# A change to a kernel

A Trainium2 kernel in raw Bass. Each change is traced through the code before it is run; then its result is given, and at the end why.

## The inputs

From the reference program:

~~~python
kernel_name = 'mk_gnn_ffn_d2_gnn_r16_1f936d'
~~~

The reference program's inputs, by name, type and shape:

~~~text
x: float32 [625, 512]
src: int32 [20000]
dst: int32 [20000]
L0_gnn_W_conv: float32 [512, 128]
L0_gnn_b_conv: float32 [128]
L0_gnn_W_lin: float32 [128, 512]
L0_gnn_b_lin: float32 [512]
L0_ffn_Wa: float32 [3, 160, 160]
L0_ffn_ba: float32 [3, 160]
L0_ffn_Ws: float32 [3, 160, 160]
L0_ffn_bs: float32 [3, 160]
L1_gnn_W: float32 [3, 512, 512]
L1_gnn_b: float32 [3, 512]
L1_ffn_Wr: float32 [15, 512]
L1_ffn_br: float32 [15]
L1_ffn_W1: float32 [16, 512, 2048]
L1_ffn_b1: float32 [16, 2048]
L1_ffn_W2: float32 [16, 2048, 512]
L1_ffn_b2: float32 [16, 512]
~~~

## The kernel

This version passes the check below. Parts that the changes do not touch are left out, as marked.

~~~python
from contextlib import ExitStack
import numpy as np
import concourse.bass as bass
from concourse import mybir
F32 = mybir.dt.float32
BF16 = mybir.dt.bfloat16
F16 = mybir.dt.float16
I32 = mybir.dt.int32
U32 = mybir.dt.uint32
ALU = mybir.AluOpType
ACT = mybir.ActivationFunctionType
AX = mybir.AxisListType
N_NODES, DIM, N_EDGES = 625, 512, 20000
NCH = 5
NC = N_NODES // NCH
KD = DIM // 128
HALF = (N_NODES + 1) // 2
NPAD = 2 * HALF
HALVES = ((0, HALF), (HALF, N_NODES))
EPS = 1e-5
RING = 4
GROUP = RING * NC
EG = N_EDGES // GROUP
LAST = NC + 2
SW = NPAD + 2
DW = NC + 1
ACT_D = 3
GE = 160
GM, GT = 128, GE - 128
CASES = 4
NT = CASES + 1
NF = 5
RESULT = 100
FCOLS = 108
CHANGED = 162
NE, HID = 16, 2048
MH = HID // 128
SA, SB_ = 64, 32
ROWS = SA + SB_
FIXED = 4
LARGE = 10
MORE = (N_NODES - 1) // SA
MAX_PAIRS = NE // 2 + -(-MORE // 2)
TAB = 2 * MAX_PAIRS
ROUND = 12582912.0
EMPTY = 8192.0
def build(nc, x, src, dst, Wconv, bconv, Wlin, blin, Wa, ba, Ws, bs, Wg, bg, Wr, br, W1, b1, W2, b2, out):
    ctx = ExitStack()
    with ctx:
        ctx.enter_context(nc.allow_non_contiguous_dma(reason="small bias columns"))
        def sb(name, shape, dt=F32):
            return ctx.enter_context(nc.sbuf_tensor(name, shape, dt))
        def sem(name):
            return ctx.enter_context(nc.semaphore(name))
        w1_sb = [sb(f"w1_{b}", [128, KD, HID]) for b in range(2)]
        w2_sb = [sb(f"w2_{b}", [128, MH, DIM]) for b in range(2)]
        xs = sb("xs", [128, NCH, DIM])
        xn = sb("xn", [128, NCH, DIM])
        XT = sb("XT", [128, 4 * NPAD])
        H = sb("H", [128, NCH * DIM])
        FB = sb("FB", [128, 4 * NPAD])
        C = sb("C", [128, NCH, NPAD])
        G = sb("G", [128, KD * DIM])
# ... lines 64 to 89 left out
        P = ctx.enter_context(nc.psum_tensor("P", [128, 8, 512], F32))
        x_dram = nc.dram_tensor("normed_rows", [N_NODES, DIM], F32, kind="Internal").ap()
        step_i = XT[:, 0:NCH * DW].bitcast(I32)
        step_at = G[:, 640:640 + NCH * DW // 2].bitcast(F16).rearrange("p (t n) -> p t n", t=NCH)
        step16 = G[:, 960:960 + DW // 2].bitcast(BF16)
        unstep = H[:, 2392:2392 + NC]
        disr = [H[0:NC, 1512 + b * DW:1512 + (b + 1) * DW] for b in range(2)]
        S = H[:, 0:RING * SW // 2].bitcast(BF16).rearrange("p (r n) -> p r n", r=RING)
        D = H[:, RING * SW // 2:RING * (SW + DW) // 2].bitcast(BF16).rearrange("p (r n) -> p r n", r=RING)
        assert RING * (SW + DW) // 2 <= 1512
        loops = G[:, 0:NCH * NC].bitcast(BF16)
        ident16 = loops[0:NC, GROUP:GROUP + NC]
# ... lines 102 to 107 left out
        blin_b = H[:, 640:640 + DIM]
        ct = [FB[0:DW, b * 628:b * 628 + GROUP + LAST] for b in range(2)]
        XTn = XT[:, :].rearrange("p (k n) -> p k n", k=KD)
        Hn = H[:, :].rearrange("p (c n) -> p c n", c=NCH)
# ... lines 112 to 123 left out
        def ffn_features(layer, t):
            if t < CASES:
                return (FB if layer else XT)[:, t * N_NODES:(t + 1) * N_NODES]
            return H[:, layer * N_NODES:(layer + 1) * N_NODES]
        def ffn_group(g):
            layer, h, t = g // (2 * NT), g // NT % 2, g % NT
            return (layer, t) + HALVES[h]
# ... lines 131 to 139 left out
        y_sb = [xs[:, NCH - 1, b * 256:(b + 1) * 256] for b in range(2)]
        y_sbB = H[:, 2176:2304]
        sel = XT[:, 2048:2048 + NCH * SA].rearrange("p (c s) -> p c s", c=NCH)
        x_row = xn[:, NCH - 1, 0:256]
        x_rowB = xn[0:2 * SB_, NCH - 1, 256:512]
        w2_two = XT[:, 0:HID].rearrange("p (m n) -> p m n", m=4)
        maps = C[:, :, :].rearrange("p c n -> p (c n)")[:, HID:NCH * NPAD]
        in_tile, tok_tile = (maps[:, i * 140:i * 140 + (TAB + 2) * NCH].rearrange("p (t c) -> p t c", c=NCH) for i in range(2))
        slots = maps[:, 280:280 + NCH * SA].rearrange("p (c s) -> p c s", c=NCH)
        slotsB = maps[:, 600:600 + NCH * SB_].rearrange("p (c s) -> p c s", c=NCH)
        rows_f = maps[:, 760:760 + 3 * (TAB + 2)].rearrange("p (a t) -> p a t", a=3)
        rows_i = maps[:, 850:850 + 3 * (TAB + 2)].bitcast(I32).rearrange("p (a t) -> p a t", a=3)
        row_in, row_inB, row_outB, *row_out = (maps[:, 940 + i:941 + i].bitcast(I32) for i in range(5))
        row_inB = row_inB[0:2 * SB_, :]
        row_one = maps[:, 945:946].bitcast(I32)
        row_one_f = maps[:, 946:947]
        half_ofB = maps[:, 950:951]
        spos = maps[:, 955:955 + NCH]
        b1_nat = H[0:2 * NE, 0:HID // 2]
        b1T = FB[:, 1536:1536 + NE * (MH + 1)].rearrange("p (e m) -> p e m", e=NE)
        b1T_flat = FB[:, 1536:1536 + NE * (MH + 1)]
        bT = [FB[:, 1824 + b * (MH + 1):1824 + (b + 1) * (MH + 1)] for b in range(2)]
        w1_two = [G[:, 0:HID]] + [a[:, :, :].rearrange("p c n -> p (c n)")[:, 0:HID] for a in (C, xs, xn)]
        b2_rows = FB[:, 1900:1900 + DIM]
        part, half_of, quarter_of, part_t = (small[:, 756 + i:757 + i] for i in range(4))
        token = small[:, 721:721 + NCH]
        def sv(at, *dims):
            n = int(np.prod(dims))
            v = small[:, at:at + n]
            names = " ".join(f"d{i}" for i in range(len(dims)))
            if len(dims) > 1:
                v = v.rearrange(f"p ({names}) -> p {names}", **{f"d{i}": d for i, d in enumerate(dims)})
            return v
        leaf = sv(150, NCH, NE)
        keys = sv(716, NCH)
        oh16 = small[:, 230:230 + NCH * NE // 2].bitcast(BF16).rearrange("p (c e) -> p c e", e=NE)
        s_edges, s_x, s_wconv, s_blin, s_cols = (sem(n) for n in ("edges_in", "x_in", "wconv_in", "blin_in", "cols_in"))
        s_wlin, s_ffnw, s_win, s_gw, s_bg2 = (sem(n) for n in ("wlin_in", "ffnw_in", "win_in", "gnnw_in", "bg2_in"))
        s_w1 = [[sem(f"w1_in{b}_{j}") for j in range(2)] for b in range(2)]
        s_w2_two = sem("w2_in_tile2_quarter")
        s_w1_two, s_w2_end, s_w1q = sem("w1_in_tiles2_5"), sem("w2_in_end"), sem("tile0_w1_block_used")
        s_w2 = [[sem(f"w2_in{b}_{h}") for h in range(2)] for b in range(2)]
        s_iota, s_ident, s_rev, s_ones, s_loops, s_winz = (sem(n) for n in
            ("iota_ready", "ident_ready", "rev_ready", "ones_ready", "loops_ready", "win_cleared"))
        s_pool = sem("pool_chain")
        s_wz = sem("ffn_weights_cleared")
        s_dve = sem("dve_chain")
        s_var, s_std, s_ln = sem("var_ready"), sem("std_ready"), sem("layernorm_ready")
        s_tp, s_tpc = sem("transposed"), sem("transposed_copied")
        s_h0, s_h0c = sem("h0_ready"), sem("h0_copied")
        s_onehot, s_used, s_dhot = ([sem(f"{name}{t}") for t in range(NCH)] for name in ("onehot_ready", "onehot_used", "target_steps_ready"))
        s_er, s_mm, s_ecol, s_mmrow, s_range = (sem(n) for n in ("edge_floats", "group_min_max", "edge_columns", "min_max_rows", "ranges_ready"))
        s_stepi, s_unstep = sem("step_places"), sem("unstep_ready")
        s_blk, s_ahead = sem("block_counted"), sem("feature_columns_ready")
        s_cast = sem("edge_columns_copied")
        s_sq, s_deg, s_ct, s_turned, s_A = (sem(n) for n in
            ("sqrt_degree_ready", "degree_ready", "block_copied", "block_turned", "adjacency_ready"))
        s_agg0, s_agg0c, s_lin, s_x1 = sem("agg0_ready"), sem("agg0_copied"), sem("lin_ready"), sem("x1_ready")
        s_feat, s_fT, s_fTc, s_wmid, s_wmidc = (sem(n) for n in ("feat_ready", "featT", "featT_copied", "wmid_T", "wmid_copied"))
        s_fm, s_fd, s_fa, s_y3 = sem("ffn_mm"), sem("ffn_dve_copied"), sem("ffn_act_copied"), sem("ffn_out_ready")
        s_fz = sem("features_cleared")
        s_sel, s_selx, s_row1, s_idx1 = (sem(n) for n in ("tile0_selector_ready", "tile1_selector_ready", "tile1_tokens", "tile1_rows_known"))
        s_y3c, s_wint = sem("ffn_out_copied"), sem("win_tail_copied")
        s_xsum = sem("x1_plus_norm")
        s_gh, s_ghc, s_ga, s_gac, s_x3 = (sem(n) for n in ("gnn_h", "gnn_h_copied", "gnn_agg", "gnn_agg_copied", "x3_ready"))
        s_lg, s_oh, s_rank, s_table = (sem(n) for n in ("logits", "onehot16", "ranks", "table_ready"))
        s_wrz, s_fold, s_lgT, s_lgc = (sem(n) for n in ("router_cleared", "fold_ready", "logits_by_feature", "logits_copied"))
        s_b2, s_b1, s_b1T, s_b1Tc = (sem(n) for n in
            ("b2_in", "b1_in", "b1_transposed", "b1_copied"))
        s_b2z, s_xst, s_ost, s_slots, s_rows, s_idx = (sem(n) for n in
            ("b2_cleared", "normed_stored", "x3_stored", "slots_ready", "slot_rows", "row_numbers"))
        s_xr, s_xrB, s_rowB = sem("tile_rows_in"), sem("more_rows_in"), sem("more_cleared")
        s_yst, s_ystB = [sem(f"tile_out_stored{b}") for b in range(2)], sem("more_out_stored")
        s_ycpB, s_rin, s_held, s_yfree = sem("more_out_copied"), sem("row_numbers_picked"), sem("gpsimd_held"), sem("tile_out_free")
        s_xrow, s_xrowc = sem("tile0_rows"), sem("tile0_rows_copied")
        s_xT, s_xTc = sem("tile_transposed"), sem("tile_copied")
        s_h, s_hc, s_hT, s_gelu, s_l2 = (sem(n) for n in ("hidden_bank", "hidden_copied", "hidden_transposed", "gelu_done", "expert_out"))
        s_bTc, s_ycp, s_w1u = sem("tile_bias_copied"), sem("y_copied"), sem("w1_rows_used")
        s_xTB, s_xTBc, s_hB, s_hBc, s_hTB, s_geluB = (sem(n) for n in ("more_transposed",
            "more_copied", "more_hidden", "more_hidden_copied", "more_hidden_transposed", "more_gelu"))
        block = ctx.enter_context(nc.Block())
        ALL_CHUNKS = ((0, NCH),)
        LAST_CHUNKS = ((0, 3), (3, 4), (4, 5))
        def rows16(n):
            return ((0, n // 16 * 16), (n // 16 * 16, n))
        n_ffnw = [0]
        @block.sync
        def _(sp):
# ... lines 228 to 265 left out
            for b in range(2):
# ... lines 267 to 269 left out
                for h in range(2):
                    sp.dma_start(w2_sb[b][:, 8 * h:8 * h + 8, :],
                                 W2[b, h * HID // 2:(h + 1) * HID // 2, :].rearrange("(p m) n -> p m n", p=128)).then_inc(s_w2[b][h], 16)
            sp.wait_ge(s_blk, NCH)
# ... lines 274 to 284 left out
            def w1_block(e, k):
                j, r = k // 2, k % 2
                return W1[e, j * 256:(j + 1) * 256, :].rearrange("(p r) n -> p r n", r=2)[:, r, :]
            def first_of_two(k):
                sp.dma_start(w1_two[k], w1_block(2, k)).then_inc(s_w1_two, 16)
            first_of_two(0)
            sp.wait_ge(s_b2z, 1)
# ... lines 292 to 309 left out
            for k in range(KD):
                if k < KD - 1:
                    sp.wait_ge(s_w1q, k + 1)
                else:
                    sp.wait_ge(s_h, 2)
                sp.dma_start(w1_sb[0][:, k, :], w1_block(3, k)).then_inc(s_w1[0][k // 2], 16)
            sp.wait_ge(s_table, 1)
            load_end = sp.value_load(npairs_t[0:1, 1:2], min_val=NE // 2 - 2, max_val=MAX_PAIRS - 2)
            def expert(i):
                return sp.value_load(tab[0:1, bass.ds(i, 1)], min_val=0, max_val=NE - 1)
            e = expert(4)
            for k in range(KD):
                j, r = k // 2, k % 2
                if k < KD - 1:
                    sp.wait_ge(s_w1q, KD - 1 + k + 1)
                else:
                    sp.wait_ge(s_h, 4)
                sp.dma_start(w1_sb[1][:, k, :], W1[bass.ds(e, 1), j * 256:(j + 1) * 256, :].rearrange("a (p r) n -> p (a r) n", r=2)[:, r, :]).then_inc(s_w1[1][j], 16)
            for q in range(1, 4):
                h, r = q // 2, q % 2
                sp.wait_ge(s_l2, q + 1)
                sp.dma_start(w2_sb[0][:, 4 * q:4 * q + 4, :],
                             W2[2, h * HID // 2:(h + 1) * HID // 2, :].rearrange("(p m) n -> p m n", p=128)[:, 4 * r:4 * r + 4, :]).then_inc(s_w2[0][h], 16)
            def half_used(j, user):
                if j == 0:
                    sp.wait_ge(s_w1u, user)
                else:
                    sp.wait_ge(s_h, 2 * user + 2)
            def load_w1(i, b, user):
                e = expert(i)
                for j in range(2):
                    half_used(j, user)
                    sp.dma_start(w1_sb[b][:, 2 * j:2 * j + 2, :],
                                 W1[bass.ds(e, 1), j * 256:(j + 1) * 256, :].rearrange("a (p r) n -> p (a r) n", r=2)).then_inc(s_w1[b][j], 16)
            def load_w1_five():
                e = expert(5)
                for k in range(KD):
                    j, r = k // 2, k % 2
                    half_used(j, 2)
                    sp.dma_start(w1_two[k], W1[bass.ds(e, 1), j * 256:(j + 1) * 256, :].rearrange("a (p r) n -> p (a r) n", r=2)[:, r, :]).then_inc(s_w1_two, 16)
            def load_w2(i, b, end=False):
                e = expert(i)
                for h in range(2):
                    w = W2[bass.ds(e, 1), h * HID // 2:(h + 1) * HID // 2, :].rearrange("a (p m) n -> p (a m) n", p=128)
                    sp.wait_ge(s_l2, 4 * (i - 2) + 2 * h + 2)
                    if end and h == 1:
                        sp.dma_start(w2_sb[b][:, 8:12, :], w[:, 0:4, :]).then_inc(s_w2[b][1], 16)
                        sp.dma_start(w2_sb[b][:, 12:16, :], w[:, 4:8, :]).then_inc(s_w2_end, 16)
                    else:
                        sp.dma_start(w2_sb[b][:, 8 * h:8 * h + 8, :], w).then_inc(s_w2[b][h], 16)
            load_w2(3, 1)
            load_w1_five()
            load_w2(4, 0)
            load_w1(6, 0, user=3)
            load_w2(5, 1)
            load_w1(7, 1, user=4)
            load_w2(6, 0)
            load_w2(7, 1)
            with sp.Fori(3, load_end) as p:
                for b in range(2):
                    load_w1(2 * p + b + 2, b, user=2 * p + b)
                    load_w2(2 * p + b + 2, b)
            for b in range(2):
                load_w1(2 * load_end + b + 2, b, user=2 * load_end + b)
                load_w2(2 * load_end + b + 2, b, end=(b == 1))
        @block.gpsimd
        def _(pool):
            n = [0]
            def link(ins):
                n[0] += 1
                ins.then_inc(s_pool, 1)
                pool.wait_ge(s_pool, n[0])
            nc.gpsimd.iota(iota_i[:, :], pattern=[[1, NPAD]], base=0, channel_multiplier=0).then_inc(s_iota, 1)
            nc.gpsimd.iota(part_i, pattern=[[0, 1]], base=0, channel_multiplier=1)
            nc.gpsimd.iota(rev_i, pattern=[[0, NCH * 4], [-1, 16]], base=16, channel_multiplier=0).then_inc(s_rev, 1)
            nc.gpsimd.memset(wnat[:, 4, :], 0.0)
            nc.gpsimd.memset(b3_c[:, :], 0.0)
            nc.gpsimd.memset(w3_T, 0.0).then_inc(s_wz, 1)
            nc.gpsimd.memset(wr_T[:, :, :], 0.0).then_inc(s_wrz, 1)
            link(nc.gpsimd.memset(ident[:, :], 0.0))
            nc.gpsimd.affine_select(out=ident[:, :], in_=ident[:, :], compare_op=ALU.not_equal, fill=1.0, base=0,
                                    pattern=[[-1, 128]], channel_multiplier=1).then_inc(s_ident, 1)
            nc.gpsimd.iota(step_i, pattern=[[2 * NC, NCH], [2, DW]], base=-1, channel_multiplier=0).then_inc(s_stepi, 1)
            nc.gpsimd.memset(ones[:, :], 1.0).then_inc(s_ones, 1)
            link(nc.gpsimd.memset(ones16[:, :], 1.0))
            nc.gpsimd.affine_select(out=tri16[:, :], in_=ones16[:, :], compare_op=ALU.is_gt, fill=0.0, base=0,
                                    pattern=[[1, 128]], channel_multiplier=-1).then_inc(s_ones, 1)
            nc.gpsimd.memset(S[:, :, NPAD:SW], 1.0).then_inc(s_ones, 1)
# ... lines 398 to 401 left out
            nc.gpsimd.affine_select(out=step16, in_=step16, compare_op=ALU.is_ge, fill=0.0, base=0,
                                    pattern=[[-1, DW]], channel_multiplier=1).then_inc(s_loops, 1)
            link(nc.gpsimd.memset(unstep, 0.0))
            link(nc.gpsimd.affine_select(out=unstep, in_=unstep, compare_op=ALU.not_equal, fill=0.5, base=0,
                                         pattern=[[-1, NC]], channel_multiplier=1))
            nc.gpsimd.affine_select(out=unstep, in_=unstep, compare_op=ALU.not_equal, fill=-0.5, base=-1,
                                    pattern=[[-1, NC]], channel_multiplier=1).then_inc(s_unstep, 1)
            nc.gpsimd.memset(G[:, 1024:1024 + 4 * GE], 0.0).then_inc(s_winz, 1)
# ... lines 410 to 420 left out
            def hold(sem, value):
                pool.wait_ge(sem, value)
                pool.sem_inc(s_held, 1)
            def pick(to, which, i, count):
                nc.gpsimd.tensor_copy(to, rows_i[0:to.shape[0], which, bass.ds(i, 1)]).then_inc(s_rin, 1)
                hold(s_rin, count)
            def gather(i, count):
                pick(row_in, 0, i, count)
                nc.gpsimd.indirect_dma_start(out=x_row, out_offset=None, in_=x_dram.rearrange("t (g n) -> (t g) n", g=2),
                                             in_offset=bass.IndirectOffsetOnAxis(ap=row_in, axis=0),
                                             bounds_check=2 * N_NODES - 1, oob_is_err=False).then_inc(s_xr, 16)
            def scatter(p, b, count):
                i = 2 * p + b
                if not (isinstance(p, int) and p == 0):
                    hold(s_yst[b], 16 * p)
                pool.sem_inc(s_yfree, 1)
                pick(row_out[b], 0, i, count)
                hold(s_ycp, i + 2)
                nc.gpsimd.indirect_dma_start(out=out.rearrange("t (g n) -> (t g) n", g=2),
                                             out_offset=bass.IndirectOffsetOnAxis(ap=row_out[b], axis=0), in_=y_sb[b], in_offset=None,
                                             bounds_check=2 * N_NODES - 1, oob_is_err=False, compute_op=ALU.add).then_inc(s_yst[b], 16)
# ... lines 442 to 457 left out
            def move_rows(p, b):
                i = 2 * p + b
                hold(s_xT, i + 2)
                gather(i + 2, 2 * i + 3)
                scatter(p, b, 2 * i + 4)
                if isinstance(p, int) and i == LARGE:
                    pool.wait_ge(s_ycpB, 1)
                    nc.gpsimd.indirect_dma_start(out=out.rearrange("t (g n) -> (t g) n", g=4),
                                                 out_offset=bass.IndirectOffsetOnAxis(ap=row_outB, axis=0), in_=y_sbB, in_offset=None,
                                                 bounds_check=4 * N_NODES - 1, oob_is_err=False, compute_op=ALU.add).then_inc(s_ystB, 16)
# ... lines 468 to 483 left out
        def _(act):
            batch_no = [0]
            def sqrt_var(batches=ALL_CHUNKS):
                for first, end in batches:
                    batch_no[0] += 1
                    act.wait_ge(s_var, batch_no[0])
                    nc.scalar.activation(rstd[0:NC, first:end], rstd[0:NC, first:end], ACT.Sqrt).then_inc(s_std, 1)
            tp_no = [0]
            def copy_chunk(c, bank):
                tp_no[0] += 1
                act.wait_ge(s_tp, tp_no[0])
                nc.scalar.activation(XTn[:, :, c * NC:(c + 1) * NC], P[:, bank, 0:KD * NC].rearrange("p (k n) -> p k n", k=KD),
                                     ACT.Copy).then_inc(s_tpc, 1)
            def copy_transposed(bank=0):
                for c in range(NCH):
                    copy_chunk(c, bank + c)
            act.wait_ge(s_ones, 3)
            nc.scalar.activation(rstd[0:1, 0:1], ones[0:1, 0:1], ACT.Sqrt)
# ... lines 502 to 510 left out
            act.wait_ge(s_range, 1)
            def groups(t):
                length = act.value_load(ranges[0:1, 1, t:t + 1], min_val=1, max_val=EG)
                return (act.value_load(ranges[0:1, 0, t:t + 1], min_val=0, max_val=EG - 1) if t else 0), length
            def target_onehots(t, of):
                lo_g, length = of
                with act.Fori(0, length) as u:
                    for j in range(ACT_D):
                        act.wait_ge(s_used[t], u * RING + j + 1)
                        nc.scalar.activation(D[0:NC, j, :], step_at[0:NC, t, :], ACT.Sign, bias=ef[0:NC, 1, j, bass.ds(lo_g + u, 1)],
                                             scale=-1.0).then_inc(s_dhot[t], 1)
            def root_degree(t):
                act.wait_ge(s_deg, t + 1)
                if t >= 2:
                    act.wait_ge(s_A, t - 1)
                nc.scalar.activation(disr[t % 2], P[0:NC, 2 * (t % 3) + 1, 128:128 + DW], ACT.Sqrt, bias=ones[0:NC, 0:1]).then_inc(s_sq, 1)
            of = groups(0)
            target_onehots(0, of)
            of = groups(1)
            def copy_block(t):
                b0 = 2 * (t % 3)
                act.wait_ge(s_blk, t + 1)
                if t >= 2:
                    act.wait_ge(s_turned, t - 1)
                nc.scalar.activation(ct[t % 2][:, 0:GROUP], P[0:DW, b0, 0:GROUP], ACT.Copy)
                nc.scalar.activation(ct[t % 2][:, GROUP:GROUP + LAST], P[0:DW, b0 + 1, 0:LAST], ACT.Copy).then_inc(s_ct, 1)
            copy_block(0)
            act.wait_ge(s_wmid, 1)
            nc.scalar.activation(wmid[:, 0:4, :], P[:, 6, :].rearrange("p (b n) -> p b n", b=4), ACT.Copy).then_inc(s_wmidc, 1)
            nc.scalar.activation(wmid[:, 4, :], P[:, 7, 128:256], ACT.Copy).then_inc(s_wmidc, 1)
            act.wait_ge(s_wrz, 1)
            nc.scalar.activation(wr_T[:, :, 0:15], P[:, 7, 0:KD * 15].rearrange("p (k o) -> p k o", k=KD), ACT.Copy).then_inc(s_wmidc, 1)
            sqrt_var()
            copy_chunk(0, 4)
            copy_chunk(1, 5)
            target_onehots(1, of)
            copy_chunk(2, 6)
            for t in range(1, NCH):
                if t < NCH - 1:
                    target_onehots(t + 1, groups(t + 1))
                root_degree(t - 1)
                copy_block(t)
                if t == 4:
                    copy_chunk(3, 6)
            root_degree(NCH - 1)
            def scaled_h0(c):
                act.wait_ge(s_A, c + 1)
                act.wait_ge(s_h0, max(1, c - 1))
                nc.scalar.activation(h0[0:NC, c, :], P[0:NC, 7, c * 128:(c + 1) * 128] if c < 3 else P[0:NC, c + 1, 0:128],
                                     ACT.Copy, scale=dis_c[0:NC, c:c + 1]).then_inc(s_h0c, 1)
            for c in range(3):
                scaled_h0(c)
            copy_chunk(4, 6)
            for c in range(3, NCH):
                scaled_h0(c)
            act.wait_ge(s_cols, 16 * 4)
            for i, (a, b) in enumerate(HALVES):
                act.wait_ge(s_agg0, i + 1)
                nc.scalar.activation(agg0[:, a:b], P[:, 2 + i, 0:b - a], ACT.Identity, bias=bconv_c[:, 0:1]).then_inc(s_agg0c, 1)
            sqrt_var()
            act.wait_ge(s_ffnw, n_ffnw[0])
            for g in range(1, 4 * NT, 2):
                layer, t, a, b = ffn_group(g)
                act.wait_ge(s_fm, g + 1)
                nc.scalar.activation(ffn_features(layer, t)[:, a:b], P[:, g % 8, 0:b - a], ACT.Relu,
                                     bias=(bf_c[:, t:t + 1] if layer else 0.0)).then_inc(s_fa, 1)
            for h, (a, b) in enumerate(HALVES):
                act.wait_ge(s_y3, h + 1)
                nc.scalar.activation(y3T[:, a:b], P[:, 4 + h, 0:b - a], ACT.Identity, bias=b3_c[:, 0:1]).then_inc(s_y3c, 1)
            sqrt_var()
            copy_transposed()
            for l in range(2):
                for g in range(2 * KD):
                    m, (a, b) = g // 2, HALVES[g % 2]
                    act.wait_ge(s_ga, l * (2 * KD) + g + 1)
                    nc.scalar.activation(XTn[:, m, a:b], P[:, (5 + g) % 8, 0:b - a], ACT.Relu,
                                         bias=bg_c[:, l, m:m + 1]).then_inc(s_gac, 1)
            sqrt_var(LAST_CHUNKS[0:2])
            for c in range(4):
                copy_chunk(c, 2 + c)
            sqrt_var(LAST_CHUNKS[2:3])
            act.wait_ge(s_lgT, 1)
            nc.scalar.activation(lgT[:, 0:4 * NC], P[:, 7, 0:4 * NC], ACT.Copy).then_inc(s_lgc, 1)
            copy_chunk(4, 6)
            nc.scalar.activation(rstd[0:1, 0:1], ones[0:1, 0:1], ACT.Gelu)
            act.sem_inc(s_ycp, 1)
# ... lines 597 to 606 left out
            def tile_out(p, b):
                i = 2 * p + b
                more = isinstance(p, int) and i == LARGE
                act.wait_ge(s_bTc, i + 1)
                for rd in range(2):
# ... lines 612 to 642 left out
        def _(pe):
            def keep_warm(n, data, bank=7, width=DIM):
                for _ in range(n):
                    nc.tensor.matmul(P[:, bank, 0:width], ident[0:NC, :], data, start=True, stop=True)
# ... lines 647 to 650 left out
            mm.then_inc(s_mmrow, 1)
            pe.wait_ge(s_er, 1)
            for i in range(2):
                for j in range(RING):
                    at = (i * RING + j) * EG
                    t = nc.tensor.transpose(P[0:NC, 6, at:at + EG], er[:, i, j * NC:(j + 1) * NC], ident[0:EG, 0:EG])
            t.then_inc(s_ecol, 1)
            four = ident[0:NC, :].unsqueeze(1).to_broadcast([NC, 4, 128])
            pe.wait_ge(s_ones, 3)
            for _ in range(4):
                nc.tensor.matmul(P[:, 5, :], ones16[:, :], tri16[:, :].unsqueeze(1).to_broadcast([128, 4, 128]), start=True, stop=True)
            pe.wait_ge(s_ones, 3)
            pe.wait_ge(s_loops, 1)
            pe.wait_ge(s_range, 1)
            def count_block(t):
                b0 = 2 * (t % 3)
                if t >= 3:
                    pe.wait_ge(s_A, t - 2)
                length = pe.value_load(ranges[0:1, 1, t:t + 1], min_val=1, max_val=EG)
                w = GROUP - t * NC
                nc.tensor.matmul(P[0:DW, b0, 0:4 * NC], step16[0:NC, :], loops[0:NC, w:w + 4 * NC], start=True, stop=False, skip_group_check=True)
                nc.tensor.matmul(P[0:DW, b0 + 1, 0:LAST], step16[0:NC, :], loops[0:NC, w + 4 * NC:w + 4 * NC + LAST],
                                 start=True, stop=False, skip_group_check=True)
                with pe.Fori(0, length) as u:
                    for j in range(RING):
                        pe.wait_ge(s_onehot[t], u * RING + j + 1)
                        if j < ACT_D:
                            pe.wait_ge(s_dhot[t], u * ACT_D + j + 1)
                        nc.tensor.matmul(P[0:DW, b0, 0:GROUP], D[0:NC, j, :], S[0:NC, j, 0:GROUP], start=False, stop=False, skip_group_check=True)
                        nc.tensor.matmul(P[0:DW, b0 + 1, 0:LAST], D[0:NC, j, :], S[0:NC, j, GROUP:GROUP + LAST],
                                         start=False, stop=False, skip_group_check=True).then_inc(s_used[t], 1)
                for i in range(2):
                    mm = nc.tensor.matmul(P[0:DW, b0 + i, 0:2], step16[0:NC, :], loops[0:NC, 0:2], start=False, stop=True, skip_group_check=True)
                    if i == 0 and t < NCH - 1:
                        mm.then_inc(s_used[t + 1], RING)
                mm.then_inc(s_blk, 1)
            def turn_block(t):
                b0 = 2 * (t % 3)
                pe.wait_ge(s_ct, t + 1)
                pe.wait_ge(s_unstep, 1)
                nc.tensor.matmul(P[0:NC, b0 + 1, 0:NC], ct[t % 2][:, 4 * NC:5 * NC], unstep[0:DW, :], start=True, stop=True)
                deg = ct[t % 2][:, GROUP + LAST - 1:GROUP + LAST]
                nc.tensor.matmul(P[0:NC, b0 + 1, 128:128 + NC], deg.to_broadcast([DW, NC]), unstep[0:DW, :], start=True, stop=True)
                nc.tensor.matmul(P[0:NC, b0 + 1, 128 + NC:128 + DW], unstep[0:DW, :], deg, start=True, stop=True).then_inc(s_deg, 1)
                for m in range(4):
                    tr = nc.tensor.matmul(P[0:NC, b0, m * NC:(m + 1) * NC], ct[t % 2][:, m * NC:(m + 1) * NC], unstep[0:DW, :], start=True, stop=True)
                tr.then_inc(s_turned, 1)
            def transpose_chunk(c, bank):
                for k in range(KD):
                    t = nc.tensor.transpose(P[:, bank, k * NC:(k + 1) * NC], xn[0:NC, c, k * 128:(k + 1) * 128], ident[0:NC, 0:NC])
                t.then_inc(s_tp, 1)
            def conv_chunk(c, bank, at):
                pe.wait_ge(s_tpc, c + 1)
                for k in range(KD):
                    mm = nc.tensor.matmul(P[0:NC, bank, at:at + 128], XTn[:, k, c * NC:(c + 1) * NC],
                                          wconv[:, k, :], start=(k == 0), stop=(k == KD - 1))
                if c >= 2:
                    mm.then_inc(s_h0, 1)
            count_block(0)
            pe.wait_ge(s_ffnw, n_ffnw[0])
            pe.wait_ge(s_range, 1)
            for k in range(5):
                bank, at = (6, k * 128) if k < 4 else (7, 128)
                nc.tensor.transpose(P[:, bank, at:at + 128], wnat[:, k, :], ident[:, :])
            for k in range(KD):
                t = nc.tensor.transpose(P[:, 7, k * 15:(k + 1) * 15], wr_nat[:, k * 128:(k + 1) * 128], ident[0:15, 0:15])
            t.then_inc(s_wmid, 1)
            turn_block(0)
            pe.wait_ge(s_wmidc, 3)
            for c, bank in ((0, 4), (1, 5), (2, 6)):
                pe.wait_ge(s_ln, c + 1)
                transpose_chunk(c, bank)
            pe.wait_ge(s_wconv, 16)
            conv_chunk(0, 7, 0)
            count_block(1)
            conv_chunk(1, 7, 128)
            count_block(2)
            turn_block(1)
            conv_chunk(2, 7, 256)
            pe.wait_ge(s_ln, NCH)
            count_block(3)
            turn_block(2)
            transpose_chunk(3, 6)
            count_block(4)
            turn_block(3)
# ... lines 736 to 742 left out
            def transpose_norm(bank=0):
                ln_no[0] += 1
                for c in range(NCH):
                    pe.wait_ge(s_ln, (ln_no[0] - 1) * NCH + c + 1)
                    transpose_chunk(c, bank + c)
# ... lines 748 to 772 left out
            def bank_free(g):
                if g >= 8:
                    pe.wait_ge(evicted[g % 2], (g - 8) // 2 + 1)
                return g % 8
            def part(t):
                return slice(t * GT, (t + 1) * GT)
# ... lines 779 to 819 left out
            def gnn_h(l, first=False):
                pe.wait_ge(s_gw, 16 * (l + 1))
                for c in range(NCH):
                    if first:
                        pe.wait_ge(s_tpc, NCH + c + 1)
                    for k in range(KD):
                        if not first and c == 0 and k in (0, KD - 1):
                            pe.wait_ge(s_gac, l * (2 * KD) - (2 if k == 0 else 0))
                        mm = nc.tensor.matmul(P[0:NC, c, :], XTn[:, k, c * NC:(c + 1) * NC], Gw[:, k, :], start=(k == 0), stop=(k == KD - 1))
                    mm.then_inc(s_gh, 1)
# ... lines 830 to 847 left out
            def logits(bank, a, b):
                for k in range(KD):
                    mm = nc.tensor.matmul(P[32 * k:32 * (k + 1), bank, 0:b - a], wr_T[:, k, :], XTn[:, k, a:b], start=True, stop=True)
                mm.then_inc(s_lgT, 1)
            def logit_rows(c):
                return nc.tensor.matmul(P[0:NC, 1, c * 16:(c + 1) * 16], lgT[:, c * NC:(c + 1) * NC], fold, start=True, stop=True)
# ... lines 854 to 883 left out
            def turn_rows(i):
                for j in range(2):
                    t = nc.tensor.transpose(P[:, 6, 256 + j * 128:256 + (j + 1) * 128], x_row.rearrange("p (n r) -> p r n", r=2)[:, j, :], ident[:, :])
                t.then_inc(s_xT, 1)
# ... lines 888 to 906 left out
            def slot_tokens():
                pe.wait_ge(s_slots, 1)
                for which, n, at in ((0, SA, slots), (1, SB_, slotsB), (2, SB_, slotsB)):
                    for c in range(NCH):
                        for g in range(2 if which == 2 else 128 // n):
                            mm = nc.tensor.matmul(P[g * n:(g + 1) * n, 5, 256 + which * 32:256 + which * 32 + TAB + 2], at[0:NC, c, :],
                                                  tok_tile[0:NC, :, c], start=(c == 0), stop=(c == NCH - 1), skip_group_check=True)
                mm.then_inc(s_rows, 1)
            def first_layer(p, b):
                i = 2 * p + b
                more = isinstance(p, int) and i == LARGE
                early = isinstance(p, int) and i < 2
                pe.wait_ge(s_xTc, i + 1)
                static = isinstance(p, int) and p < 3
                own = not (static and i in (2, 5))
                buffer = (0, 1, None, 0, 1, None)[i] if static else b
                blocks = [w1_sb[buffer][:, k, :] for k in range(KD)] if own else w1_two
                w1a = [w.rearrange("p (h n g r) -> p h g n r", h=2, g=2, r=4) for w in blocks]
                def first_ready(j):
                    if not own:
                        pe.wait_ge(s_w1_two, 16 * KD * (1 if i == 2 else 2))
                    elif static:
                        pe.wait_ge(s_w1[buffer][j], {0: 16, 1: 16, 3: 48, 4: 48}[i])
                    else:
                        pe.wait_ge(s_w1[b][j], 16 * p + 16)
                def first_a(h, k):
                    for g in range(2):
                        mm = nc.tensor.matmul(P[g * SA:(g + 1) * SA, h, :], xT[b][:, k, :], w1a[k][:, h, g],
                                              start=(k == 0), stop=(k == KD - 1))
                    if k == KD - 1:
                        mm.then_inc(s_h, 1)
                    elif h == 1 and early:
                        mm.then_inc(s_w1q, 1)
                    elif early and i == 1 and h == 0 and k == 2:
                        mm.then_inc(s_w1u, 1)
                    elif h == 1 and k == 1 and not more:
                        mm.then_inc(s_w1u, 1)
                def first_b(k):
                    for g in range(4):
                        mm = nc.tensor.matmul(P[g * SB_:(g + 1) * SB_, 2, :], xTB[:, k, :], w1a[k][:, g // 2, g % 2],
                                              start=(k == 0), stop=(k == KD - 1))
                    if k == KD - 1:
                        mm.then_inc(s_hB, 1)
                    elif k == 1:
                        mm.then_inc(s_w1u, 1)
                if more:
                    pe.wait_ge(s_xTBc, 1)
                for j in range(2):
# ... lines 955 to 961 left out
                    for k in ks:
                        first_a(0, k)
                    if more and j == 1:
                        for k in ks:
                            first_b(k)
                    for k in ks:
                        first_a(1, k)
                    if more and j == 0:
                        for k in ks:
                            first_b(k)
            def tile(p, b, end=False):
                i = 2 * p + b
                more = isinstance(p, int) and i == LARGE
                first = isinstance(p, int) and i == 0
                second = isinstance(p, int) and i == 1
                def turn(to, h):
                    for j in range(4):
                        t = nc.tensor.transpose(P[:, to, j * 128:(j + 1) * 128], h_sb[:, h, j * 128:(j + 1) * 128], ident[:, :])
                    return t
                if not second:
                    first_layer(p, b)
                if first:
                    pe.wait_ge(s_xr, 16)
                    turn_rows(1)
                pe.wait_ge(s_hc, 2 * i + 1)
                turn(3, 0).then_inc(s_hT, 1)
                pe.wait_ge(s_bTc, i + 1)
                pe.wait_ge(s_ycp, i + 1)
                for g in range(2):
                    nc.tensor.matmul(P[g * SA:(g + 1) * SA, 7, 0:256], bT[b][:, MH:MH + 1].to_broadcast([128, SA]),
                                     b2_rows[:, g * 256:(g + 1) * 256], start=True, stop=False)
                if not (first or second or end):
                    pe.wait_ge(s_xr, 16 * i + 16)
                    turn_rows(i + 1)
                pe.wait_ge(s_hc, 2 * i + 2)
                turn(4, 1).then_inc(s_hT, 1)
                if first:
                    first_layer(0, 1)
                    slot_tokens()
                def second_a(q):
                    apart = isinstance(p, int) and i == 2
                    if apart and q == 0:
                        pe.wait_ge(s_w2_two, 16)
                    elif q % 2 == 0 or (apart and q == 1):
                        if b or first or q < 2:
                            pe.wait_ge(s_w2[b][q // 2], 16 * (p + 1))
                        else:
                            pe.wait_ge(s_w2[0][1], 16 * (p + 2))
                    elif end and q == 3:
                        pe.wait_ge(s_w2_end, 16)
                    pe.wait_ge(s_gelu, 4 * i + q + 1)
                    for m in range(4 * q, 4 * q + 4):
                        for g in range(2):
                            w2 = w2_two[:, m] if apart and q == 0 else w2_sb[b][:, m]
                            mm = nc.tensor.matmul(P[g * SA:(g + 1) * SA, 7, 0:256], hT[:, m, :], w2[:, g * 256:(g + 1) * 256],
                                                  start=False, stop=(m == MH - 1))
                    if not more:
                        mm.then_inc(s_l2, 1)
                def second_b(q):
                    pe.wait_ge(s_geluB, q + 1)
                    if q == 0:
                        for g in range(4):
                            nc.tensor.matmul(P[g * SB_:(g + 1) * SB_, 5, 0:128], bT[b][:, MH:MH + 1].to_broadcast([128, SB_]),
                                             b2_rows[:, g * 128:(g + 1) * 128], start=True, stop=False)
                    for m in range(4 * q, 4 * q + 4):
                        for g in range(4):
                            mm = nc.tensor.matmul(P[g * SB_:(g + 1) * SB_, 5, 0:128], hTB[:, m, :], w2_sb[b][:, m, g * 128:(g + 1) * 128],
                                                  start=False, stop=(m == MH - 1))
                    mm.then_inc(s_l2, 1)
                second_a(0)
                if more:
                    pe.wait_ge(s_hBc, 1)
                    turn(0, 2).then_inc(s_hTB, 1)
                    second_a(1)
                    second_a(2)
                    second_b(0)
                    second_b(1)
                    second_a(3)
                    second_b(2)
                    second_b(3)
                    return
                for q in range(1, 4):
                    if second and q == 3:
                        pe.wait_ge(s_xr, 32)
                        turn_rows(2)
                    second_a(q)
            for p in range(3):
                for b in range(2):
                    tile(p, b)
            pe.wait_ge(s_table, 1)
            last = pe.value_load(npairs_t[0:1, 0:1], min_val=NE // 2 - 1, max_val=MAX_PAIRS - 1)
            with pe.Fori(3, LARGE // 2) as p:
                for b in range(2):
# ... lines 1055 to 1065 left out
            for b in range(2):
                tile(last, b, end=(b == 1))
        @block.vector
        def _(dve):
            n = [0]
            def link(ins):
                n[0] += 1
                ins.then_inc(s_dve, 1)
                dve.wait_ge(s_dve, n[0])
# ... lines 1075 to 1105 left out
            def groups(t):
                length = dve.value_load(ranges[0:1, 1, t:t + 1], min_val=1, max_val=EG)
                return (dve.value_load(ranges[0:1, 0, t:t + 1], min_val=0, max_val=EG - 1) if t else 0), length
            def onehots(t, of):
                lo_g, length = of
                with dve.Fori(0, length) as u:
                    for j in range(RING):
                        dve.wait_ge(s_used[t], u * RING + j + 1)
                        hot = ts(S[0:NC, j, 0:NPAD], iota[0:NC, :], ef[0:NC, 0, j, bass.ds(lo_g + u, 1)], None, ALU.is_equal)
                        if j >= ACT_D:
                            hot = ts(D[0:NC, j, :], step_at[0:NC, t, :], ef[0:NC, 1, j, bass.ds(lo_g + u, 1)], 2.0, ALU.is_lt, ALU.mult)
                        hot.then_inc(s_onehot[t], 1)
            def into_c(t):
                b0, cols = 2 * (t % 3), slice(t * NC, (t + 1) * NC)
                dve.wait_ge(s_sq, t + 1)
                link(nc.vector.reciprocal(disr[t % 2], disr[t % 2]))
                nc.vector.tensor_copy(dis_c[0:NC, t:t + 1], disr[t % 2][:, NC:DW])
                dve.wait_ge(s_turned, t + 1)
                tt(C[0:NC, 0:4, cols], P[0:NC, b0, 0:4 * NC].rearrange("p (m n) -> p m n", m=4),
                   disr[t % 2][:, 0:NC].unsqueeze(1).to_broadcast([NC, 4, NC]), ALU.mult)
                tt(C[0:NC, 4, cols], P[0:NC, b0 + 1, 0:NC], disr[t % 2][:, 0:NC], ALU.mult).then_inc(s_A, 1)
            batch_no = [0]
            def norm(chunk_ready=None, batches=ALL_CHUNKS, ahead=0, halves=False):
                for first, end in batches:
                    for c in range(first, end):
                        if chunk_ready:
                            chunk_ready(c)
                        last = nc.vector.bn_stats(stats2[0:NC, c, 0, :] if halves else stats[0:NC, c, :], xs[0:NC, c, 0:CHANGED if halves else DIM])
                    link(last)
                    for c in range(first, end):
                        last = nc.vector.bn_aggr(mv[0:NC, c, :], stats2[0:NC, c].rearrange("p s v -> p (s v)") if halves else stats[0:NC, c, :])
                    link(last)
                    ts(rstd[0:NC, first:end], mv[0:NC, first:end, 1], EPS, None, ALU.add).then_inc(s_var, 1)
                    batch_no[0] += 1
                    dve.wait_ge(s_std, batch_no[0])
                    link(nc.vector.reciprocal(rstd[0:NC, first:end], rstd[0:NC, first:end]))
                    if ahead:
                        for c in range(first, end):
                            last = ts(xn[0:NC, c, 0:ahead], xs[0:NC, c, 0:ahead], mv[0:NC, c, 0:1], rstd[0:NC, c:c + 1], ALU.subtract, ALU.mult)
                        link(last)
                        dve.sem_inc(s_ahead, 1)
                        continue
                    for c in range(first, end):
                        ts(xn[0:NC, c, :], xs[0:NC, c, :], mv[0:NC, c, 0:1], rstd[0:NC, c:c + 1], ALU.subtract, ALU.mult).then_inc(s_ln, 1)
            of = groups(0)
# ... lines 1151 to 1166 left out
            def x1_chunk(c):
                dve.wait_ge(s_lin, c + 1)
                tt(xs[0:NC, c, :], xs[0:NC, c, :], P[0:NC, c, :], ALU.add).then_inc(s_x1, 1)
                dve.wait_ge(s_x1, c + 1)
# ... lines 1171 to 1233 left out
            def x3_chunk(c):
                dve.wait_ge(s_ga, 4 * KD + c + 1)
                link(tt(xn[0:NC, c, :], P[0:NC, (5 + c) % 8, :], bg2_b[0:NC, :], ALU.add))
                stt(xs[0:NC, c, :], xn[0:NC, c, :], 0.0, xs[0:NC, c, :], ALU.max, ALU.add).then_inc(s_x3, 1)
                dve.wait_ge(s_x3, c + 1)
# ... lines 1239 to 1285 left out
            def copy_inputs(i, b):
                dve.wait_ge(s_xT, i + 1)
                nc.vector.tensor_copy(xT[b].rearrange("p (g j) s -> p j g s", g=2),
                                      P[:, 6, 256:512].rearrange("p (j g s) -> p j g s", j=2, g=2)).then_inc(s_xTc, 1)
# ... lines 1290 to 1334 left out
            def number_rows():
# ... lines 1336 to 1351 left out
                for which, per, of in ((0, 2.0, half_of), (1, 4.0, quarter_of), (2, 2.0, half_ofB)):
# ... lines 1353 to 1356 left out
                    ts(rows_i[0:rows, which, :], rows_f[0:rows, which, :], of[0:rows, :], None, ALU.add).then_inc(s_idx, 1)
            def tile_copies(p, b, end=False):
                i = 2 * p + b
                if isinstance(p, int) and i == 0:
                    number_rows()
                    return
                e = dve.value_load(tab[0:1, bass.ds(i, 1)], min_val=0, max_val=NE - 1)
                for t in range(2):
                    dve.wait_ge(s_h, 2 * i + t + 1)
                    nc.vector.tensor_copy(h_sb[:, t, :].rearrange("p (r n) -> p r n", r=4), P[:, t, :].rearrange("p (n r) -> p r n", r=4)).then_inc(s_hc, 1)
                    if t == 0:
                        nc.vector.tensor_copy(bT[b], b1T_flat[:, bass.ds(e * (MH + 1), MH + 1)]).then_inc(s_bTc, 1)
                if isinstance(p, int) and i == LARGE:
                    dve.wait_ge(s_hB, 1)
                    nc.vector.tensor_copy(h_sb[:, 2, :].rearrange("p (r n) -> p r n", r=4), P[:, 2, :].rearrange("p (n r) -> p r n", r=4)).then_inc(s_hBc, 1)
                if not end:
                    copy_inputs(i + 1, 1 - b)
            for b in range(2):
# ... lines 1375 to 1386 left out
            for b in range(2):
                tile_copies(last, b, end=(b == 1))
_INS = ["x", "src", "dst", "L0_gnn_W_conv", "L0_gnn_b_conv", "L0_gnn_W_lin", "L0_gnn_b_lin", "L0_ffn_Wa", "L0_ffn_ba",
        "L0_ffn_Ws", "L0_ffn_bs", "L1_gnn_W", "L1_gnn_b", "L1_ffn_Wr", "L1_ffn_br", "L1_ffn_W1", "L1_ffn_b1",
        "L1_ffn_W2", "L1_ffn_b2"]
def kernel(**inputs):
# ... lines 1393 to 1398 left out
    for name in _INS:
        a = _np.ascontiguousarray(inputs[name])
        arrays[f"in_{name}"] = a
        args.append(nc.dram_tensor(f"in_{name}", a.shape, _mybir.dt.from_np(a.dtype), kind="ExternalInput").ap())
    args.append(nc.dram_tensor("out_0", (N_NODES, DIM), _mybir.dt.float32, kind="ExternalOutput").ap())
# ... lines 1404 to 1407 left out
~~~

## The check

Each version is built for the chip and then run in the instruction-level simulator with its race detector on. The run must end, and the outputs must be finite and agree with the reference within bounds. A version can fail by a data race, a semaphore race, a deadlock, NaN or inf, wrong values, a read of memory that it has not written, or a refusal by the build. The simulator fills memory that was never written with NaN and refuses most reads of bytes that still belong to an earlier tile.

## Change 1, to the kernel above

~~~diff
--- before.py
+++ after.py
@@ -548,10 +548,12 @@
             for t in range(1, NCH):
                 if t < NCH - 1:
                     target_onehots(t + 1, groups(t + 1))
-                root_degree(t - 1)
-                copy_block(t)
-                if t == 4:
-                    copy_chunk(3, 6)
+                if t < NCH - 1:
+                    root_degree(t - 1)
+                    copy_block(t)
+            copy_block(NCH - 1)
+            root_degree(NCH - 2)
+            copy_chunk(3, 6)
             root_degree(NCH - 1)
             def scaled_h0(c):
                 act.wait_ge(s_A, c + 1)
@@ -688,10 +690,10 @@
                 b0 = 2 * (t % 3)
                 pe.wait_ge(s_ct, t + 1)
                 pe.wait_ge(s_unstep, 1)
-                nc.tensor.matmul(P[0:NC, b0 + 1, 0:NC], ct[t % 2][:, 4 * NC:5 * NC], unstep[0:DW, :], start=True, stop=True)
                 deg = ct[t % 2][:, GROUP + LAST - 1:GROUP + LAST]
                 nc.tensor.matmul(P[0:NC, b0 + 1, 128:128 + NC], deg.to_broadcast([DW, NC]), unstep[0:DW, :], start=True, stop=True)
                 nc.tensor.matmul(P[0:NC, b0 + 1, 128 + NC:128 + DW], unstep[0:DW, :], deg, start=True, stop=True).then_inc(s_deg, 1)
+                nc.tensor.matmul(P[0:NC, b0 + 1, 0:NC], ct[t % 2][:, 4 * NC:5 * NC], unstep[0:DW, :], start=True, stop=True)
                 for m in range(4):
                     tr = nc.tensor.matmul(P[0:NC, b0, m * NC:(m + 1) * NC], ct[t % 2][:, m * NC:(m + 1) * NC], unstep[0:DW, :], start=True, stop=True)
                 tr.then_inc(s_turned, 1)
~~~

### Trace

1. Hunk by hunk.
 - Hunk 1 (ACT): for t=1..3 the loop body stays. The t=4 tail becomes `copy_block(4)`, `root_degree(3)`, `copy_chunk(3, 6)`, `root_degree(4)`, where it was `root_degree(3)`, `copy_block(4)`, `copy_chunk(3, 6)`, `root_degree(4)`. It touches ct[0], disr[1], banks 2, 3, 1 and 6, and s_blk, s_turned, s_ct, s_deg, s_A, s_sq, s_tp, s_tpc.
 - Hunk 2 (PE, `turn_block`): the matmul into `P[0:NC, b0 + 1, 0:NC]` moves from before the two degree matmuls to after the one carrying `.then_inc(s_deg, 1)`. It touches bank b0+1, s_deg and s_turned.

2. ACT order by hand. t=1: onehots(2), root_degree(0), copy_block(1). t=2: onehots(3), root_degree(1), copy_block(2). t=3: onehots(4), root_degree(2), copy_block(3). t=4: both guards are false. Then comes the new tail. Every call still occurs once.

3. Can `copy_block(4)` ahead of `root_degree(3)` deadlock? It waits s_blk>=5 and s_turned>=3. PE issues `count_block(3)`, `turn_block(2)`, `transpose_chunk(3, 6)`, `count_block(4)`, `turn_block(3)`. `count_block(4)` waits s_A>=2, which needs into_c(1), hence s_sq>=2 from root_degree(1), already issued. Its ACT one-hots were issued at t=3. The DVE call order for t=4 is in left-out lines; however, into_c(3) needs s_turned>=4, which comes from turn_block(3), behind count_block(4) on PE, so onehots(4) must already precede into_c(3) in a version that ends. Nothing needed by s_blk=5 depends on s_sq=4. No cycle.

4. Does early `copy_block(4)` overwrite live data? ct[0] was last read by turn_block(2). s_turned>=3 is incremented by its last matmul, and MATMULs complete in program order, so all its reads are covered. It reads banks 2 and 3; turn_block(3) works in b0=0, banks 0 and 1. These are separate banks.

5. `root_degree(3)` writes disr[1] after s_deg>=4 and s_A>=2; into_c(1) is the previous user and increments s_A to 2. `copy_chunk(3, 6)` keeps tp_no=4 in order, and s_sq values still rise in t order. `root_degree(4)` waits s_deg>=5 and s_A>=3. The call of turn_block(4) is left out, but both its producer s_ct=5 and s_tpc=4 still come before `root_degree(4)`. Hunk 1 closes on those waits.

6. Hunk 2, the s_turned reader. into_c reads `P[0:NC, b0 + 1, 0:NC]` after `dve.wait_ge(s_turned, t + 1)`. s_turned is on the last m-loop matmul, issued after the moved one, so the values are complete. ct[t % 2] reuse is also behind s_turned. The data that DVE consumes is right.

7. Hunk 2, accumulate bits: the moved matmul has start=True and clears bits of bank b0+1, not data. The degree columns 128:254 hold finished sums, and no later matmul adds to them before the block is reused. Their values survive.

8. Hunk 2, the s_deg reader. Does anything order the moved matmul against ACT? ACT runs `act.wait_ge(s_deg, t + 1)` and then reads `P[0:NC, 2 * (t % 3) + 1, 128:128 + DW]`. For t=0 this is bank 1, columns 128..253, partitions 0..124. The increment is attached to the matmul into 253; the next PE instruction writes bank 1, columns 0..124, on the same partitions. PE has no wait between them, and ACT does not wait s_turned>=t+1. `if t >= 2: act.wait_ge(s_A, t - 1)` concerns block t-2 only.
 Before the change the PE work after s_deg went to bank b0, so the increment covered every write to b0+1.

9. Are disjoint columns enough? The Trainium skill's PSUM page says a TensorE write and a ScalarE read on one bank × quadrant at the same time raise PSUM_COLLISION, disjoint columns included, and that guarding must go by bank × quadrant. Here all four quadrants are shared. The pair is unordered for each t: t=0 bank 1, t=1 bank 3, t=2 bank 5, t=3 bank 1, t=4 bank 3. For t=0 ACT may arrive late, since it is busy with other work, but no semaphore makes it so. At t=4 ACT has little between `copy_chunk(3, 6)` and the wait, so it is likely parked on s_deg when the moved matmul starts.

10. DVE against ACT in bank b0+1: into_c waits s_sq>=t+1 before its reads, so that pair remains ordered.

11. Weighing: hunk 1 is a sound reordering. The hunk 2 values would be right if accesses never overlapped, so wrong numbers or a hang are not first. The missing order between the moved TensorE write and the square-root read of the same bank is present on every schedule. The forecast is a PSUM bank conflict reported as a race; the remaining doubt is whether the detector judges by bank or by bytes.

Verdict before the run: it fails with a data race (chance of passing: 10 in 100).

### Result

The version failed with a data race.

~~~text
PsumBankConflict: PSUM bank conflict (core 0): Activation READ(P) and the earlier PE WRITE(P) both use PSUM bank 1, partitions 0-31, and nothing orders them: the earlier instruction is PE instruction #447 and engine Activation is only synchronized with PE instructions through #446.
Prior Instruction I-2191 :  PE Matmult out=[dt.float32@P_set+512:[[4096, 125], [1, 125]]] in=[dt.float32@H_set+2392:[[2560, 126], [1, 125]], dt.float32@FB_set+1128:[[2504, 126], [1, 125]]] start_tensor_calc=True stop_tensor_calc=True tile_size=(128, 128) tile_position=(0, 0) 
Current Instruction I-1397 : ACT Activation wait:S[adjacency_ready]>=2 out=[dt.float32@H_set+1638:[[2560, 125], [1, 126]]] in=[dt.float32@P_set+640:[[4096, 125], [1, 126]], dt.float32@ones_set:[[16, 125], [1, 1]], 1, 0] func=ActivationFunctionType.Sqrt  update:S[sqrt_degree_ready]++1
~~~

## Trying a fix

Steps 8 and 9 found it. Bank 1 at H_set+1638 is `root_degree(3)`: `s_deg` covers #446, while #447 is the moved matmul. Step 9's claim for t=0 is too wide: `s_used[2]` already orders it. The increment must follow every bank write; PE waiting on `s_sq` would deadlock `turn_block(0)`.

~~~diff
--- before.py
+++ after.py
@@ -693,6 +693,6 @@
                 deg = ct[t % 2][:, GROUP + LAST - 1:GROUP + LAST]
                 nc.tensor.matmul(P[0:NC, b0 + 1, 128:128 + NC], deg.to_broadcast([DW, NC]), unstep[0:DW, :], start=True, stop=True)
-                nc.tensor.matmul(P[0:NC, b0 + 1, 128 + NC:128 + DW], unstep[0:DW, :], deg, start=True, stop=True).then_inc(s_deg, 1)
-                nc.tensor.matmul(P[0:NC, b0 + 1, 0:NC], ct[t % 2][:, 4 * NC:5 * NC], unstep[0:DW, :], start=True, stop=True)
+                nc.tensor.matmul(P[0:NC, b0 + 1, 128 + NC:128 + DW], unstep[0:DW, :], deg, start=True, stop=True)
+                nc.tensor.matmul(P[0:NC, b0 + 1, 0:NC], ct[t % 2][:, 4 * NC:5 * NC], unstep[0:DW, :], start=True, stop=True).then_inc(s_deg, 1)
                 for m in range(4):
                     tr = nc.tensor.matmul(P[0:NC, b0, m * NC:(m + 1) * NC], ct[t % 2][:, m * NC:(m + 1) * NC], unstep[0:DW, :], start=True, stop=True)
~~~

The degree matmuls stay first, but `s_deg` now rises on the last write to bank `b0 + 1`; the remaining `m` loop writes only `b0`, so ACT reads a quiet bank. The count stays one per block, and `start=True` clears bits, not the degree data. No wait is added, and none lies between the old and the new place of the increment, so no new cycle arises. The remaining doubt is hunk 1 against the left-out DVE order, where `into_c(3)` likely follows `onehots(4)`. Chance of passing: 93 in 100.

The patched version passed the check.

The run confirms the cause: the bank conflict is gone and the check passes; the patched version was not run on a chip. This cures the fault, giving up the overlap of the moved matmul with the square root; the degree matmuls stay first. Of hunk 2 only that order is left: as before the change, `s_deg` rises after all three writes to bank `b0 + 1`. "The increment must follow every bank write" is too strong: `root_degree` waiting for `s_turned` at `t + 1` would also order the pair. Hunk 1 passed together with this patch.

## Why change 1 failed

The rule, from the Trainium skill's PSUM page, is that two engines have to be ordered per bank and 32-partition quadrant, whatever the columns. Before the change, `.then_inc(s_deg, 1)` sat on the last write of `turn_block` to bank `b0 + 1`, PE matmuls complete in program order, and the `m` loop writes only `b0`. That protected the square-root read.

On a chip, an actual overlap raises `PSUM_COLLISION` and can corrupt the read; whether it happens depends on timing (not run).

The trace in hindsight. Step 8 decided it.

Step 9 is false in "The pair is unordered for each t: t=0 bank 1" and "no semaphore makes it so". Besides the wait on `s_used[2]`, ACT runs `copy_chunk(0, 4)` before `root_degree(0)`, and that waits for transposes issued after `turn_block(0)`. For t=2, `target_onehots(4, ...)` comes first and waits for `s_used[4]` increments of `count_block(4)`, issued after `turn_block(2)`, once its loop has more than one trip; t=1 is alike through `target_onehots(3, ...)` and `count_block(3)`. The printed lines show t=3 open: `copy_block(4)` waits only for `s_blk` of `count_block(4)` and `s_turned` of `turn_block(2)`, both issued before `turn_block(3)`. The case t=4 rests on a left-out `turn_block(4)` call.

The failing run settles the doubt in step 11: the checker judges by bank. Step 3 infers the left-out DVE order, since the kernel before the change ends; the patched version keeps hunk 1 and ended, so its order did not deadlock in that run.

To carry over. When a matmul moves past the one that carries a semaphore increment, check whether another engine relies on that increment to read or write any column of the same bank in a quadrant that the matmul writes, and for each trip look for other waits that still order the pair.
